# A change to a kernel

A Trainium2 kernel in raw Bass. Each change is traced through the code before it is run; then its result is given, and at the end why.

## The inputs

From the reference program:

~~~python
kernel_name = 'mk_gnn_ffn_d1_gnn_r8_e6b54f'
_drawn_inputs = setup_inputs
def setup_inputs(seed: int=0):
    np.random.seed(seed)
    _w = jnp.asarray
    def _rec_inputs():
        import jax
        import jax.numpy as jnp
        _gk = jax.random.key(seed)
        x = -0.0006008 + 1.001 * jax.random.normal(jax.random.fold_in(_gk, 1), (6250, 256), jnp.float32)
        src = jax.random.randint(jax.random.fold_in(_gk, 2), (100000,), 0, 6250, jnp.int32)
        dst = jax.random.randint(jax.random.fold_in(_gk, 3), (100000,), 0, 6250, jnp.int32)
        _o = jnp.argsort(dst, stable=True)
        src = src[_o]
        dst = dst[_o]
        return (x, src, dst)
    x, src, dst = _rec_inputs()
    def _L0_gnn_setup():
        import jax, jax.numpy as jnp
        import numpy as np
        N_NODES = 1250
        N_EDGES = 40000
        D_IN = 256
        D_OUT = 256
        key = jax.random.key(seed)
        k1, k2, k3, k4 = jax.random.split(key, 4)
        x = jax.random.normal(k1, (N_NODES, D_IN), dtype=jnp.float32)
        edge_index = jax.random.randint(k2, (2, N_EDGES), 0, N_NODES, dtype=jnp.int64)
        weight = jax.random.normal(k3, (2 * D_IN, D_OUT), dtype=jnp.float32) / np.sqrt(2 * D_IN)
        bias = jax.random.normal(k4, (D_OUT,), dtype=jnp.float32)
        return {'x': x, 'edge_index': edge_index, 'weight': weight, 'bias': bias}
    _L0_gnn_all = _L0_gnn_setup()
    _L0_gnn_in = {k: v for k, v in _L0_gnn_all.items() if k in ('weight', 'bias')}
    del _L0_gnn_all
    def _L0_ffn_setup():
        import math
        import jax, jax.numpy as jnp
        import numpy as np
        CAPACITY_FACTOR = 1.25
        key = jax.random.key(seed)
        ks = jax.random.split(key, 5)
        B, L, D, F, E = (8, 1024, 256, 1024, 8)
        h = jax.random.normal(ks[0], (B, L, D), dtype=jnp.float32)
        gate_w = jax.random.normal(ks[1], (D, E), dtype=jnp.float32) * 0.02
        gate_b = jnp.zeros((E,), dtype=jnp.float32)
        w1 = jax.random.normal(ks[2], (E, D, F), dtype=jnp.float32) * (1.0 / math.sqrt(D))
        b1 = jnp.zeros((E, F), dtype=jnp.float32)
        w2 = jax.random.normal(ks[3], (E, F, D), dtype=jnp.float32) * (1.0 / math.sqrt(F))
        b2 = jnp.zeros((E, D), dtype=jnp.float32)
        return {'h': h, 'gate_w': gate_w, 'gate_b': gate_b, 'w1': w1, 'b1': b1, 'w2': w2, 'b2': b2}
    _L0_ffn_all = _L0_ffn_setup()
    _L0_ffn_in = {k: v for k, v in _L0_ffn_all.items() if k in ('gate_w', 'gate_b', 'w1', 'b1', 'w2', 'b2')}
    del _L0_ffn_all
    return {'x': x, 'src': src, 'dst': dst, 'L0_gnn_weight': _L0_gnn_in['weight'], 'L0_gnn_bias': _L0_gnn_in['bias'], 'L0_ffn_gate_w': _L0_ffn_in['gate_w'], 'L0_ffn_gate_b': _L0_ffn_in['gate_b'], 'L0_ffn_w1': _L0_ffn_in['w1'], 'L0_ffn_b1': _L0_ffn_in['b1'], 'L0_ffn_w2': _L0_ffn_in['w2'], 'L0_ffn_b2': _L0_ffn_in['b2']}
def setup_inputs(seed=0):
    import zlib
    import numpy as np
    out = dict(_drawn_inputs(seed))
    spreads = {'L0_ffn_gate_b': (0.0, 0.1), 'L0_ffn_b1': (0.0, 0.8), 'L0_ffn_b2': (0.0, 0.8)}
    factors = {}
    for name, (base, spread) in spreads.items():
        noise = np.random.default_rng([zlib.crc32(name.encode()), seed]).standard_normal(out[name].shape)
        drawn = base * np.exp(spread * noise) if base else spread * noise
        out[name] = jnp.asarray(drawn.astype(out[name].dtype))
    for name, factor in factors.items():
        out[name] = (out[name] * factor).astype(out[name].dtype)
    return out
~~~

## The kernel

This version passes the check below. Parts that the changes do not touch are left out, as marked.

~~~python
import numpy as np
import concourse.bass as bass
from concourse import mybir
from contextlib import ExitStack
FP32 = mybir.dt.float32
BF16 = mybir.dt.bfloat16
I32 = mybir.dt.int32
I16 = mybir.dt.int16
ALU = mybir.AluOpType
ACT = mybir.ActivationFunctionType
AX = mybir.AxisListType.X
P = 128
N = 6250
D = 256
E_EDGES = 100000
NB = -(-N // P)
LAST = N - (NB - 1) * P
TQ = 4
QE = TQ * P
QH = 98
NQ = 2 * QH
QS = 4
# ... lines 23 to 25 left out
GN = 32
GB = P // GN
# ... lines 28 to 31 left out
NG = NB // XG
EX = 8
# ... lines 34 to 38 left out
SLOTS = CH * P
# ... lines 40 to 42 left out
AW = D + 1
TRIPS = NQ // QS
# ... lines 45 to 55 left out
def gnn_moe_layer(nc, x, src, dst, gnn_w, gnn_b, gate_w, gate_b, w1, b1, w2, b2, out):
    ds = bass.ds
# ... lines 58 to 61 left out
    with ctx:
# ... lines 63 to 66 left out
        def sem(name):
            return ctx.enter_context(nc.semaphore(name))
        w1_sb = sb("w1_sb", [P, KD, EX * F], FP32)
        w2_sb = sb("w2_sb", [P, JF, EX * D], FP32)
        acc = sb("acc", [P, NB * AW], FP32)
        ring = sb("ring", [P, 2 * TQ, AW], FP32)
        dst_t = sb("dst_t", [P, NQ + 1, TQ], I16)
        src_t = sb("src_t", [P, NQ + 2, TQ], I16)
        idx = sb("idx", [P, QS * TQ], I32)
# ... lines 76 to 80 left out
        block0 = sb("block0", [P, NB], FP32)
        node_id = sb("node_id", [P, NB], FP32)
# ... lines 83 to 86 left out
        off1 = sb("off1", [P, NB], FP32)
        rstd1 = sb("rstd1", [P, NB], FP32)
# ... lines 89 to 93 left out
        qtab = sb("qtab", [1, NQ + 1, 2], I16)
        mask = sb("mask", [P, 2, GB], FP32)
# ... lines 96 to 148 left out
        qsf = carve(w2_flat, at + 10 * QE + 40, 2)
        vmax = carve(w2_flat, at + 10 * QE + 42, 1)[0:1, :]
        tabs = [carve(w2_flat, at + 10 * QE + 48 + i * 2 * TABW, 2 * TABW)[0:1, :] for i in range(4)]
        one_row = carve(w2_flat, at + 10 * QE + 48 + 8 * TABW, P)[0:1, :]
        ps_q = [pb(f"ps_q{i}", [P, 512]) for i in range(2)]
        ps_a = pb("ps_a", [P, 4, P])
        ps_b = pb("ps_b", [P, 512])
        ps_y = pb("ps_y", [P, 512])
        ps_h = pb("ps_h", [P, 512])
        ps_t = pb("ps_t", [P, JF, P])
        stage_clear = sem("stage_clear")
        stage_in = sem("stage_in")
        const_in = sem("const_in")
        b1_in = sem("b1_in")
        consts = sem("consts")
        pool_step = sem("pool_step")
        pool_turn = sem("pool_turn")
        sp_turn = sem("sp_turn")
        xin_in = [sem(f"xin_in{g}") for g in range(NG)]
        xin_rest = sem("xin_rest")
        var1_ready = sem("var1_ready")
        ln1_ready = sem("ln1_ready")
        rstd_ready = sem("rstd_ready")
        xn_dve = sem("xn_dve")
        acc_clear = sem("acc_clear")
        filler = sem("filler")
        xn_act = sem("xn_act")
        fill_out = sem("fill_out")
        tail_in = sem("tail_in")
        xn_out = sem("xn_out")
        stage_f = sem("stage_f")
        edges_t = sem("edges_t")
        edges_copied = sem("edges_copied")
        qblocks = sem("qblocks")
        qrow = sem("qrow")
        qbase = sem("qbase")
        dst_folded = sem("dst_folded")
        extra_idx = sem("extra_idx")
        extra_in = sem("extra_in")
        extra_sel = sem("extra_sel")
        extra_visit = sem("extra_visit")
        extra_added = sem("extra_added")
        qtab_ready = sem("qtab_ready")
        weights_in = sem("weights_in")
        idx_ready = sem("idx_ready")
# ... lines 194 to 199 stand in the diff
        valid_ready = sem("valid_ready")
        xb_in = sem("xb_in")
        xb_free = sem("xb_free")
        cat_ready = sem("cat_ready")
        cat_ps = sem("cat_ps")
        catt_ready = sem("catt_ready")
        z_ready = sem("z_ready")
        norm_ready = sem("norm_ready")
        x1_ready = sem("x1_ready")
        var2_ready = sem("var2_ready")
        stat2_ready = sem("stat2_ready")
        deg_ready = sem("deg_ready")
        ln2_ready = sem("ln2_ready")
        xl_ready = sem("xl_ready")
        xl_ps = sem("xl_ps")
        xlt_ready = sem("xlt_ready")
        logit_ps = sem("logit_ps")
        logit_ready = sem("logit_ready")
        exp_ready = sem("exp_ready")
        hot_ready = sem("hot_ready")
        count_ps = sem("count_ps")
        row_ready = sem("row_ready")
        x1_out = sem("x1_out")
        disp_out = sem("disp_out")
        code_ready = sem("code_ready")
        ends_ready = sem("ends_ready")
        xs_in = sem("xs_in")
        ys_in = sem("ys_in")
        bias_ready = sem("bias_ready")
        xc_ready = sem("xc_ready")
        xc_ps = sem("xc_ps")
        xct_ready = sem("xct_ready")
        hid_ps = sem("hid_ps")
        hid_ready = sem("hid_ready")
        hidt_ps = sem("hidt_ps")
        hidt_ready = sem("hidt_ready")
        y_ready = sem("y_ready")
        y_read = sem("y_read")
        res_ready = sem("res_ready")
        res_out = sem("res_out")
        res_kept = sem("res_kept")
        replay_in = [sem(f"replay_in{s}") for s in range(NRB)]
        replay_out = [sem(f"replay_out{s}") for s in range(NRB)]
        block = ctx.enter_context(nc.Block())
        def late_slot(t):
            return t - LATE
        @block.sync
        def _(sp):
            def load_x(g):
# ... lines 249 to 254 left out
                if g == NG - 1:
                    for lo, hi in ((0, LASTA), (LASTA, LAST)):
                        sp.dma_start(xin[g][lo:hi, (XG - 1) * D:XG * D], x[(NB - 1) * P + lo:(NB - 1) * P + hi, :]
                                     ).then_inc(xin_in[g], 16)
            def store_xn(g):
# ... lines 260 to 262 left out
                if g == NG - 1:
                    for lo, hi in ((0, LASTA), (LASTA, LAST)):
                        sp.dma_start(xn_d[(NB - 1) * P + lo:(NB - 1) * P + hi, :],
# ... lines 266 to 289 left out
            sp.sem_inc(sp_turn, 1)
# ... lines 291 to 301 left out
            blk, blk2 = sp.alloc_register("node_block"), sp.alloc_register("next_node_block")
            code = [sp.alloc_register(n) for n in ("chunk_row", "chunk_expert")]
            last, end, t_reg = (sp.alloc_register(n) for n in ("last_node_slot", "chunk_end", "slot"))
            def next_block(t, known):
                if known is None:
                    sp.load([blk2], ntab[0:1, ds(t, 1)])
                    return sp.snap(sp.snap(blk2, min_val=0, max_val=NB - 2) * P)
# ... lines 309 to 314 left out
            def load_xs(u):
                sp.sem_inc(sp_turn, 1)
                sp.load(code, ctab[0:1, ds(u, 1), :])
                sp.dma_start(xs[:, :], disp_d[ds(sp.snap(code[0], min_val=0, max_val=EX * SLOTS), P), :]
                             ).then_inc(xs_in, 16)
            def keep_result(u):
                sp.wait_ge(res_ready, u + 1)
                sp.sem_inc(sp_turn, 1)
                sp.dma_start(res_d[ds(u * P, P), :], ys[:, :]).then_inc(res_kept, 16)
            def load_ys(u, kept=False):
                sp.load(code, ctab[0:1, ds(u, 1), :])
                first = sp.snap(code[0], min_val=0, max_val=EX * SLOTS)
                e = sp.snap(code[1], min_val=0, max_val=EX - 1)
# ... lines 328 to 331 left out
                sp.dma_start(ys[:, :], disp_d[ds(first, P), :]).then_inc(ys_in, 16)
# ... lines 333 to 336 left out
            def next_rows_in(t, u, prev=True):
                sp.wait_ge(code_ready, u + 2)
                if prev:
                    sp.sem_inc(sp_turn, 1)
# ... lines 341 to 343 left out
            def trip(t, node=True, chunk=True, known=None, rows=P, next_known=None, next_rows=P, next_node=True,
# ... lines 345 to 349 left out
                if node:
                    if known is None:
                        sp.load([blk], ntab[0:1, ds(t, 1)])
                    b = sp.snap(sp.snap(blk, min_val=0, max_val=NB - 2) * P) if known is None else known * P
# ... lines 354 to 357 left out
                if chunk:
                    sp.wait_ge(xc_ready, u + 1)
                    sp.sem_inc(sp_turn, 1)
# ... lines 361 to 364 left out
            sp.sem_inc(sp_turn, 1)
# ... lines 366 to 368 left out
            with sp.Fori(0, EX - 1) as t:
                trip(t, chunk=False, weights=True)
                sp.wait_ge(disp_out, 16 * (t + 1))
                sp.sem_inc(sp_turn, 1)
# ... lines 373 to 377 left out
            with sp.Fori(0, PAIRS) as u:
# ... lines 379 to 383 left out
                sp.sem_inc(sp_turn, 1)
                next_rows_in(u * 2 + (C0 + 1), u)
            sp.load([last], ends[0:1, 0:1])
            sp.reg_mov(t_reg, TRIPS)
            with sp.While(lambda: sp.snap(t_reg) + 1 < sp.snap(last)):
                trip(sp.snap(t_reg, min_val=TRIPS, max_val=TABW - 4))
                sp.reg_add(t_reg, t_reg, 1)
            trip(sp.snap(t_reg, min_val=TRIPS, max_val=TABW - 4), next_known=NB - 1, next_rows=LAST)
            sp.reg_add(t_reg, t_reg, 1)
            trip(sp.snap(t_reg, min_val=TRIPS, max_val=TABW - 3), known=NB - 1, rows=LAST, next_node=False)
            sp.reg_add(t_reg, t_reg, 1)
            trip(sp.snap(t_reg, min_val=TRIPS, max_val=TABW - 2), node=False)
# ... lines 396 to 399 left out
            sp.sem_inc(sp_turn, 1)
            sp.load([end], ends[0:1, 1:2])
            with sp.While(lambda: sp.snap(t_reg) < sp.snap(end)):
                trip(sp.snap(t_reg, min_val=TRIPS, max_val=NSLOTS - 3), node=False, prev=False)
# ... lines 404 to 406 left out
            sp.sem_inc(sp_turn, 1)
        @block.gpsimd
        def _(pool):
# ... lines 410 to 422 left out
            pool.memset(ring[:, :, D:AW], 1.0).then_inc(pool_step, 1)
# ... lines 424 to 439 left out
            pool.memset(mask[:, 0, :], 1.0)
            pool.memset(mask[:, 1, :], 0.0).then_inc(pool_step, 1)
            pool.wait_ge(pool_step, 2)
            for g in range(1, GB):
                pool.memset(mask[0:g * GN, 0, g:g + 1], 0.0)
                pool.memset(mask[0:g * GN, 1, g:g + 1], 1.0)
            pool.iota(lane[:, :], [[1, P]], base=0, channel_multiplier=0, allow_small_or_imprecise_dtypes=True)
            pool.iota(block0[:, :], [[P, NB]], base=0, channel_multiplier=0, allow_small_or_imprecise_dtypes=True)
            pool.iota(node_id[:, :], [[P, NB]], base=0, channel_multiplier=1, allow_small_or_imprecise_dtypes=True)
# ... lines 449 to 463 left out
            for h in range(2):
# ... lines 465 to 470 left out
                pool.tensor_tensor(full, full, low, ALU.add).then_inc(dst_folded, 1)
            pool.wait_ge(xn_out, 16 * (NG + 2))
            last, end, t_reg = (pool.alloc_register(n) for n in ("last_node_slot", "chunk_end", "slot"))
            def extra_windows():
                v, v_end = (pool.alloc_register(m) for m in ("window", "window_end"))
                pool.wait_ge(qtab_ready, 1)
                pool.sem_inc(pool_turn, 1)
                pool.load([v_end], ends[0:1, 2:3])
                pool.reg_mov(v, 1)
                with pool.While(lambda: pool.snap(v) < pool.snap(v_end)):
                    with pool.Fori(0, NQ) as q:
                        pool.wait_ge(extra_idx, q + 1)
                        pool.sem_inc(pool_turn, 1)
# ... lines 484 to 487 left out
                    pool.reg_mov(v, v_end)
            extra_windows()
            def gather(t, k, j):
                if j == 0 and k % 2 == 0:
                    pool.wait_ge(idx_ready, t * 2 + (k // 2 + 1))
                pool.wait_ge(ring_free, (t * QS + k) * TQ + j + 1)
                pool.sem_inc(pool_turn, 1)
# ... lines 495 to 498 left out
            def dispatch(t, rows=P, fill=False):
                pool.wait_ge(x1_out, 16)
                if fill:
                    pool.sem_inc(pool_turn, 1)
                    pool.wait_ge(fill_out, 16 * (t + 1))
                    pool.sem_inc(pool_turn, 1)
                pool.wait_ge(row_ready, t + 1)
                pool.sem_inc(pool_turn, 1)
# ... lines 507 to 509 left out
            def results(t):
                pool.wait_ge(res_ready, late_slot(t) + 1)
                pool.sem_inc(pool_turn, 1)
# ... lines 513 to 520 left out
            def replay(r):
                s, use = r % NRB, r // NRB
                pool.wait_ge(replay_in[s], 16 * (use + 1))
                pool.sem_inc(pool_turn, 1)
# ... lines 525 to 527 left out
            def replays(part):
                for r in range(REPLAYS[part - 1] if part else 0, REPLAYS[part]):
# ... lines 530 to 541 left out
            with pool.Fori(0, EX) as t:
                for k in range(1, QS):
# ... lines 544 to 546 left out
            with pool.Fori(EX, TRIPS - 1) as t:
                for k in range(1, QS):
# ... lines 549 to 551 left out
            for k in range(1, QS):
                quad(TRIPS - 1, k)
            scatters(TRIPS - 1, chunk=False)
            pool.wait_ge(ring_free, 2 * TQ + NQ * TQ)
# ... lines 556 to 560 left out
            pool.reg_mov(t_reg, TRIPS)
            with pool.While(lambda: pool.snap(t_reg) + 1 < pool.snap(last)):
                scatters(pool.snap(t_reg))
                pool.reg_add(t_reg, t_reg, 1)
            for part, rows in ((1, P), (2, P), (3, LAST)):
                scatters(pool.snap(t_reg), rows=rows)
                pool.reg_add(t_reg, t_reg, 1)
                replays(part)
            pool.wait_ge(ends_ready, 1)
            pool.sem_inc(pool_turn, 1)
            pool.load([end], ends[0:1, 1:2])
            with pool.While(lambda: pool.snap(t_reg) < pool.snap(end)):
# ... lines 573 to 579 left out
        def _(act):
            def rsqrt_start(to, of, tmp, plus=0.0):
                act.activation(tmp, of, ACT.Ln, bias=plus)
                act.drain()
                return act.activation(to, tmp, ACT.Exp, scale=-0.5)
            act.preload_act_table_set("natural_log_exp_and_others")
            act.wait_ge(consts, 1)
            def rstd_start(first, groups):
                lo, hi = first * XG, (first + groups) * XG
                act.wait_ge(var1_ready, first + groups)
# ... lines 590 to 592 left out
            for m, to in enumerate((src_t, dst_t)):
                for h, ps in enumerate((ps_a, ps_t)):
                    act.wait_ge(edges_t, 2 * m + h + 1)
                    act.activation(to[:, h * QH:(h + 1) * QH, :].rearrange("p q j -> p j q"),
# ... lines 597 to 608 left out
            def gather_rows(t, half):
                act.activation(idx[:, half * 2 * TQ:(half + 1) * 2 * TQ].rearrange("p (q j) -> p q j", j=TQ),
                               src_t[:, ds(t * QS + half * 2, 2), :], ACT.Copy).then_inc(idx_ready, 1)
            def extra_windows():
                v, v_end = (act.alloc_register(m) for m in ("window", "window_end"))
                act.wait_ge(qtab_ready, 1)
                act.load([v_end], ends[0:1, 2:3])
                act.reg_mov(v, 1)
                with act.While(lambda: act.snap(v) < act.snap(v_end)):
                    with act.Fori(0, NQ) as q:
# ... lines 619 to 621 left out
                    act.wait_ge(extra_added, NQ + 1)
                    act.reg_mov(v, v_end)
# ... lines 624 to 626 left out
            blk = act.alloc_register("node_block")
            code = [act.alloc_register(n) for n in ("chunk_row", "chunk_expert")]
            last, end, t_reg = (act.alloc_register(n) for n in ("last_node_slot", "chunk_end", "slot"))
            def prepare_node(t, known=None):
                if known is None:
                    act.load([blk], ntab[0:1, ds(t, 1)])
                    known = act.snap(blk, min_val=0, max_val=NB - 2)
# ... lines 634 to 637 left out
                act.activation(cat[:, D:2 * D], acc[:, ds(known * AW, D)], ACT.Identity, scale=sm[:, 21:22]
                               ).then_inc(cat_ready, 1)
            def late_trip(t, node=True, prev=True, next_node=True, next_known=None):
# ... lines 641 to 652 left out
                e = act.snap(code[1], min_val=0, max_val=EX - 1)
# ... lines 654 to 660 left out
                hidden(c, 1, ps_q[0])
# ... lines 662 to 711 left out
            def trip(t, up=None, next_known=None):
# ... lines 713 to 715 left out
                if up is not None:
# ... lines 717 to 719 left out
                    e = act.snap(code[1], min_val=0, max_val=EX - 1)
# ... lines 721 to 728 left out
                act.wait_ge(ring_free, (t * QS + 2) * TQ + 2 * TQ)
# ... lines 730 to 747 left out
            act.reg_mov(t_reg, TRIPS)
            with act.While(lambda: act.snap(t_reg) + 1 < act.snap(last)):
                late_trip(act.snap(t_reg, min_val=TRIPS, max_val=TABW - 4))
                act.reg_add(t_reg, t_reg, 1)
            late_trip(act.snap(t_reg, min_val=TRIPS, max_val=TABW - 3), next_known=NB - 1)
            act.reg_add(t_reg, t_reg, 1)
            late_trip(act.snap(t_reg, min_val=TRIPS, max_val=TABW - 2), next_node=False)
            act.reg_add(t_reg, t_reg, 1)
            late_trip(act.snap(t_reg, min_val=TRIPS, max_val=TABW - 1), node=False)
# ... lines 757 to 759 left out
            with act.While(lambda: act.snap(t_reg) < act.snap(end)):
                late_trip(act.snap(t_reg, min_val=TRIPS, max_val=NSLOTS - 1), node=False, prev=False)
# ... lines 762 to 764 left out
        def _(pe):
            pe.sem_inc(ring_free, 2 * TQ)
            pe.sem_inc(xl_ps, 1)
            pe.sem_inc(y_ready, 1)
            pe.sem_inc(visit_done, 1)
            pe.wait_ge(consts, 1)
            pe.wait_ge(stage_f, 1)
            for m, staged in enumerate((src_f, dst_f)):
                for h, ps in enumerate((ps_a, ps_t)):
                    if m:
                        pe.wait_ge(edges_copied, h + 1)
                        pe.wait_ge(dst_folded, h + 1)
                    for j in range(TQ):
                        last = pe.transpose(ps[:, j, 0:QH], staged[0:QH, h * QE + j * P:h * QE + (j + 1) * P],
                                            ident[0:QH, 0:QH])
                    last.then_inc(edges_t, 1)
            pe.wait_ge(b1_in, 16)
            pe.wait_ge(edges_copied, 3)
            pe.transpose(ps_a[:, 0, 0:EX * JF], b1_r, ident[0:EX * JF, 0:EX * JF]).then_inc(edges_t, 1)
            pe.wait_ge(qblocks, 1)
            for m in range(6):
                to = ps_b[0:1, m * QH:(m + 1) * QH] if m < 4 else ps_h[0:1, (m - 4) * QH:(m - 3) * QH]
                last = pe.matmul(to, qmf[0:QH, m:m + 1], ident[0:QH, 0:QH],
                                 start=True, stop=True)
            last.then_inc(qrow, 1)
            pe.wait_ge(vrow, 1)
            pe.matmul(ps_b[:, 0:TABW], one_row[:, 0:P], tabs[3][:, 0:TABW], start=True, stop=True
                      ).then_inc(valid_ps, 1)
            code = [pe.alloc_register(m) for m in ("chunk_row", "chunk_expert")]
            last, end, t_reg = (pe.alloc_register(m) for m in ("last_node_slot", "chunk_end", "slot"))
            pe.wait_ge(qtab_ready, 2)
            def extra_windows():
                v, v_end, i = (pe.alloc_register(m) for m in ("window", "window_end", "extra"))
                pe.load([v_end], ends[0:1, 2:3])
                pe.reg_mov(v, 1)
                pe.reg_mov(i, 1)
                with pe.While(lambda: pe.snap(v) < pe.snap(v_end)):
                    with pe.Fori(0, NQ) as q:
                        pe.reg_mov(v, 1)
                        with pe.While(lambda: pe.snap(v) < pe.snap(v_end)):
                            pe.wait_ge(extra_sel, pe.snap(i))
                            pe.wait_ge(extra_in, 16 * TQ * (q + 1))
                            for j in range(TQ):
                                mm = pe.matmul(ps_q[0][:, 0:AW], sel[:, 0, j, :], ring[:, j, 0:AW],
                                               start=(j == 0), stop=(j == TQ - 1))
                            mm.then_inc(extra_visit, 1)
                            pe.reg_add(i, i, 1)
                            pe.reg_add(v, v, 1)
            extra_windows()
# ... lines 814 to 819 stand in the diff
                                   start=(j == 0), stop=(j == TQ - 1), skip_group_check=True)
                    mm.then_inc(ring_free, 1)
                    if j == TQ - 1:
                        pe.matmul(ps[:, AW + 1:AW + 2], ones[:, :], ones[:, 0:1], start=True, stop=True,
                                  skip_group_check=True).then_inc(visit_done, 1)
                    if j < len(between):
                        between[j]()
            def trip(t, u=None, quads=True, node=True, prev=True, up_half=False, down_half=False, rows=P):
                chunk = not quads
                u = late_slot(t) if u is None else u
                c = u + 1
                def load_expert():
                    pe.load(code, ctab[0:1, ds(u, 1), :])
                def expert():
                    return pe.snap(code[1], min_val=0, max_val=EX - 1)
                def cat_transposes():
                    pe.wait_ge(cat_ready, t + 1)
                    for k in range(2 * KD):
                        last_ = pe.transpose(ps_a[:, k, :], cat[:, k * P:(k + 1) * P], ident[:, :])
                    last_.then_inc(cat_ps, 1)
                def xc_transposes():
                    pe.wait_ge(xc_ready, c)
                    for k in range(KD):
                        last_ = pe.transpose(ps_t[:, k, :], hid[:, k * P:(k + 1) * P], ident[:, :])
                    last_.then_inc(xc_ps, 1)
                def linear(h):
                    if h == 0:
                        pe.wait_ge(catt_ready, t + 1)
                    for k in (2 * h, 2 * h + 1):
                        last_ = pe.matmul(ps_a[:, 0:KD, :], cat_t[:, k, :], gw_sb[:, k, :],
                                          start=(k == 0), stop=(k == 2 * KD - 1))
                    if h == 1:
                        last_.then_inc(z_ready, 1)
                def up(h):
                    if h == 0:
                        pe.wait_ge(xct_ready, c)
                    elif quads:
                        pe.wait_ge(hid_ready, 2 * c - 1)
                    to = ps_q[0] if h and not quads else ps_h
                    for k in range(KD):
                        last_ = pe.matmul(to[:, :], xc_t[:, k, :],
                                          w1_sb[:, k, ds(expert() * F + h * 512, 512)],
                                          start=(k == 0), stop=(k == KD - 1))
                    last_.then_inc(hid_ps, 1)
                def hid_transposes(h):
# ... lines 865 to 916 left out
                if quads:
                    for k in range(QS):
# ... lines 919 to 931 left out
            pe.reg_mov(t_reg, TRIPS)
            with pe.While(lambda: pe.snap(t_reg) < pe.snap(last) + 1):
                trip(pe.snap(t_reg, min_val=TRIPS, max_val=TABW - 2), quads=False)
                pe.reg_add(t_reg, t_reg, 1)
            trip(pe.snap(t_reg, min_val=TRIPS, max_val=TABW - 1), quads=False, node=False, rows=LAST)
# ... lines 937 to 939 left out
            with pe.While(lambda: pe.snap(t_reg) < pe.snap(end)):
                trip(pe.snap(t_reg, min_val=TRIPS, max_val=NSLOTS - 1), quads=False, node=False, prev=False)
                pe.reg_add(t_reg, t_reg, 1)
        @block.vector
        def _(dve):
            dve.sem_inc(extra_added, 1)
            def edge_lists():
                dve.memset(src_t[:, NQ:NQ + 2, :], 0)
                dve.memset(dst_t[:, NQ:NQ + 1, :], PAD_DST)
                dve.memset(ps_q[1][:, 0:AW], 0.0)
# ... lines 950 to 965 left out
            def quad_windows():
                dve.tensor_copy(qb[0:QH, :], qgi[0:QH, :])
                dve.tensor_tensor(qsf[0:QH, :], qfirst[0:QH, :], qlo[0:QH, :], ALU.add)
# ... lines 969 to 978 left out
            def quad_table():
                dve.wait_ge(qrow, 1)
                dve.memset(qtab[0:1, NQ:NQ + 1, :], 0)
                dve.tensor_reduce(vmax, ps_h[0:1, 0:NQ], AX, ALU.max)
                dve.tensor_copy(qtab[0:1, 0:NQ, :].rearrange("o q m -> o m q"),
                                ps_b[0:1, 0:4 * QH].rearrange("o (m q) -> o m q", m=2))
                dve.drain()
                dve.tensor_scalar(ends[:, 2:3], vmax, 1.0, None, ALU.add).then_inc(qtab_ready, 1)
            def slot_tables():
                count, ta, tb, tc = tabs
                dve.memset(ta[:, :], float(NB))
                dve.drain()
                dve.tensor_reduce(ta[:, 0:TRIPS], ps_b[0:1, 0:NQ].rearrange("o (u k) -> o u k", k=QS), AX, ALU.min)
# ... lines 992 to 1015 left out
                dve.tensor_tensor(other[:, 1:TABW], cur[:, 0:TABW - 1], count[:, 0:TABW - 1], ALU.add)
                dve.drain()
                dve.tensor_copy(ntab[:, :], other[:, 0:TABW])
                dve.tensor_scalar(last_f[:, :], other[:, TRIPS + 1:TRIPS + 2], -1.0, float(TRIPS + NB), ALU.mult, ALU.add)
# ... lines 1020 to 1044 left out
            def rstds(first, groups):
                lo, hi = first * XG, (first + groups) * XG
                var, mean, r, tmp = mv1[:, 2 * lo + 1:2 * hi:2], mv1[:, 2 * lo:2 * hi:2], nt1[:, lo:hi], ln1[:, lo:hi]
                dve.wait_ge(ln1_ready, first // 2 + 1)
                dve.scalar_tensor_tensor(out=tmp, in0=var, scalar=EPS, in1=r, op0=ALU.add, op1=ALU.mult)
                dve.drain()
                dve.tensor_tensor(tmp, tmp, r, ALU.mult)
                dve.drain()
                dve.tensor_scalar(tmp, tmp, -0.5, 1.5, ALU.mult, ALU.add)
                dve.drain()
                dve.tensor_tensor(rstd1[:, lo:hi], tmp, r, ALU.mult)
                dve.drain()
                dve.scalar_tensor_tensor(out=off1[:, lo:hi], in0=mean, scalar=-1.0, in1=rstd1[:, lo:hi],
                                         op0=ALU.mult, op1=ALU.mult).then_inc(rstd_ready, 1)
            def normal(g):
                for b in range(XA, XG):
                    c = g * XG + b
                    xn = dve.tensor_scalar(xin[g][:, b * D:(b + 1) * D], xin[g][:, b * D:(b + 1) * D],
                                           mv1[:, 2 * c:2 * c + 1], rstd1[:, c:c + 1], ALU.subtract, ALU.mult)
                xn.then_inc(xn_dve, 1)
            dve.memset(dst_i[ROWSA:QH, QE:2 * QE], PAD_DST)
            dve.memset(src_i[ROWSA:QH, QE:2 * QE], 0).then_inc(stage_clear, 1)
            dve.memset(acc[:, :], 0.0)
            stats(0)
            edge_lists()
            stats(1)
            rstds(0, 2)
            for g in range(NG):
                normal(g)
                if g + 2 < NG:
                    stats(g + 2)
                if g == 1:
                    quad_windows()
                if g % 2 and g + 1 < NG:
                    rstds(g + 1, min(2, NG - g - 1))
                if g == 3:
                    quad_table()
            dve.drain()
            dve.wait_ge(consts, 1)
            dve.wait_ge(edges_copied, 5)
            def selection(q, s, window):
                return dve.scalar_tensor_tensor(
                    out=sel[:, s, :, :], in0=lane[:, :].rearrange("p (j m) -> p j m", j=1).to_broadcast((P, TQ, P)),
                    scalar=block0[:, ds(window, 1)],
                    in1=dst_t[:, ds(q, 1), :].rearrange("p q j -> p (q j)").rearrange("p (j m) -> p j m", m=1)
                    .to_broadcast((P, TQ, P)),
                    op0=ALU.add, op1=ALU.is_equal)
            def add_part(sums, part, b, first):
                to = acc[:, ds(b * AW, AW)]
                dve.scalar_tensor_tensor(out=to, in0=sums[:, 0:AW], scalar=mask[:, part, ds(first, 1)], in1=to,
                                         op0=ALU.mult, op1=ALU.add)
            slot_tables()
            dve.drain()
            pending = [[dve.alloc_register(f"first_block{i}"), dve.alloc_register(f"first_group{i}")] for i in range(2)]
            blk = dve.alloc_register("node_block")
            last, end, t_reg = (dve.alloc_register(m) for m in ("last_node_slot", "chunk_end", "slot"))
            def extra_windows():
                v, v_end, i, b = (dve.alloc_register(m) for m in ("window", "window_end", "extra", "window_block"))
                first, group = pending[0]
                dve.load([v_end], ends[0:1, 2:3])
                dve.reg_mov(v, 1)
                dve.reg_mov(i, 1)
                with dve.While(lambda: dve.snap(v) < dve.snap(v_end)):
                    with dve.Fori(0, NQ) as q:
                        dve.load(pending[0], qtab[0:1, ds(q, 1), :])
                        dve.reg_mov(v, 1)
                        with dve.While(lambda: dve.snap(v) < dve.snap(v_end)):
                            visits = dve.snap(i)
                            selection(q, 0, dve.snap(v, min_val=0, max_val=NB - 1)).then_inc(extra_sel, 1)
                            dve.wait_ge(extra_visit, visits)
                            dve.tensor_copy(sent[:, 0:AW], ps_q[0][:, 0:AW])
                            dve.drain()
                            for part in range(2):
                                dve.reg_add(b, first, v)
                                dve.reg_add(b, b, part)
                                with dve.While(lambda: dve.snap(b) < NB):
                                    add_part(sent, part, dve.snap(b, min_val=0, max_val=NB - 1),
                                             dve.snap(group, min_val=0, max_val=GB - 1))
                                    dve.reg_add(b, b, NB)
                            dve.drain()
                            dve.reg_add(i, i, 1)
                            dve.reg_add(v, v, 1)
                        dve.drain().then_inc(extra_added, 1)
            def add(s):
                first, group = pending[s]
                b = dve.snap(first, min_val=0, max_val=NB - 1)
                add_part(ps_q[s], 0, b, dve.snap(group, min_val=0, max_val=GB - 1))
                with dve.While(lambda: dve.snap(group) > 0):
                    add_part(ps_q[s], 1, dve.snap(dve.snap(first) + 1, min_val=0, max_val=NB - 1),
                             dve.snap(group, min_val=0, max_val=GB - 1))
                    dve.reg_mov(group, 0)
            def turn(t, k):
                s = (k + 1) % 2
                dve.drain()
# ... lines 1139 to 1146 stand in the diff
                    dve.load([blk], ntab[0:1, ds(t, 1)])
                    return dve.snap(blk, min_val=0, max_val=NB - 2)
                return known
            def prepare_node(t, known=None):
                c = block_of(t, known)
                def s0():
                    dve.tensor_scalar(sm[:, 21:22], acc[:, ds(c * AW + D, 1)], 1.0, None, ALU.max)
                def s1():
                    dve.reciprocal(sm[:, 21:22], sm[:, 21:22]).then_inc(deg_ready, 1)
                return [s0, s1]
            def chains(*steps):
                steps = [list(c) for c in steps if c]
                for r in range(max([len(c) for c in steps], default=0)):
                    if r:
                        dve.drain()
                    for c in steps:
                        if r < len(c):
                            c[r]()
            def nothing():
                pass
            def finish_row(t):
                def s0():
                    dve.wait_ge(count_ps, t + 1)
                    dve.tensor_tensor(g8[:, 6, :], ps_b[:, D:D + EX], seen[:, :], ALU.add)
                    dve.tensor_scalar(sm[:, 24:25], sm[:, 19:20], float(-SLOTS), float((EX + RV) * SLOTS - 1),
                                      ALU.mult, ALU.add)
                def s1():
                    dve.tensor_tensor(g8[:, 6, :], g8[:, 6, :], hot[:, :], ALU.mult)
                    dve.tensor_tensor(seen[:, :], ps_b[:, D + EX:D + 2 * EX], seen[:, :], ALU.add)
                def s2():
                    dve.tensor_reduce(sm[:, 22:23], g8[:, 6, :], AX, ALU.max)
                    dve.wait_ge(exp_ready, t + 1)
                    dve.reciprocal(sent[:, C_GATE:C_GATE + 1], sm[:, 17:18])
                def s3():
                    dve.tensor_scalar(sm[:, 23:24], sm[:, 22:23], float(CAP), float(EX * SLOTS), ALU.is_gt, ALU.mult)
                    dve.tensor_tensor(sm[:, 24:25], sm[:, 22:23], sm[:, 24:25], ALU.add)
                def s4():
                    dve.tensor_tensor(slot[:, :], sm[:, 23:24], sm[:, 24:25], ALU.add).then_inc(row_ready, 1)
                return [s0, s1, s2, s3, s4]
            def new_row(t, known):
                def s0():
                    dve.wait_ge(norm_ready, t + 1)
                    dve.wait_ge(exp_ready, t + 1)
                    dve.wait_ge(x1_out, 16 * (t + 1))
                    dve.scalar_tensor_tensor(out=row[:, 0:D], in0=ps_a[:, 0:KD, :].rearrange("p k d -> p (k d)"),
                                             scalar=sm[:, 6:7], in1=xb[:, :],
                                             op0=ALU.mult, op1=ALU.add).then_inc(xb_free, 1)
                    dve.tensor_copy(row[:, C_NODE:C_NODE + 1], node_id[:, ds(known, 1)])
                def s1():
                    dve.tensor_tensor(row[:, 0:D], row[:, 0:D], gb_sb[:, :], ALU.add).then_inc(x1_ready, 1)
# ... lines 1197 to 1200 left out
                def s4():
                    dve.tensor_scalar(sm[:, 10:11], sm[:, 9:10], EPS, None, ALU.add)
                return [s0, s1, s2, s3, s4]
            def normalise_row(t):
# ... lines 1205 to 1209 left out
                def s1():
                    dve.tensor_scalar(sm[:, 13:14], sm[:, 13:14], -0.5, 1.5, ALU.mult, ALU.add)
# ... lines 1212 to 1233 left out
            def choose(u, whole=True):
# ... lines 1235 to 1241 left out
                def top_up():
                    dve.tensor_tensor(have, have, full, ALU.add)
# ... lines 1244 to 1251 left out
                def s4():
                    dve.tensor_tensor(take, hit, taken[:, :], ALU.mult)
                    dve.tensor_scalar(ctab[0:1, ds(u + 1, 1), 1], sm[0:1, 28:29], float(EX), None, ALU.add)
                def s5():
                    dve.tensor_reduce(sm[0:1, 29:30], take, AX, ALU.max)
                    dve.scalar_tensor_tensor(out=taken[:, :], in0=hit, scalar=float(P), in1=taken[:, :],
                                             op0=ALU.mult, op1=ALU.add)
                def s6():
                    dve.scalar_tensor_tensor(out=sm[0:1, 30:31], in0=sm[0:1, 27:28], scalar=float(-SLOTS),
                                             in1=sm[0:1, 29:30], op0=ALU.mult, op1=ALU.add)
                def s7():
                    dve.tensor_scalar(ctab[0:1, ds(u + 1, 1), 0], sm[0:1, 30:31], float(EX * SLOTS), None, ALU.add)
                def s8():
                    dve.sem_inc(code_ready, 1)
                return [s0] + ([top_up] if whole else []) + [s1, s2, s3, s4, s5, s6, s7, s8]
            def result(u, t=None):
                c = u + 1
                y, keep, lim = b2_b, cat[:, 0:D], cat[:, D:2 * D]
                def s0():
# ... lines 1271 to 1274 left out
                    dve.scalar_tensor_tensor(out=y[:, :], in0=ps_y[:, 0:D], scalar=ys[:, C_GATE:C_GATE + 1],
                                             in1=b2_b[:, :], op0=ALU.mult, op1=ALU.add).then_inc(y_read, 1)
                def s2():
                    dve.tensor_scalar(lim, y[:, :], -1e4, 1e4, ALU.max, ALU.min)
                    dve.tensor_tensor(keep, y[:, :], y[:, :], ALU.is_equal)
                def s3():
                    dve.tensor_tensor(lim, lim, keep, ALU.mult)
                def s4():
                    dve.tensor_scalar(keep.bitcast(I32), y[:, :], 0.0, 0.0, ALU.mult, ALU.is_equal)
                def s5():
                    dve.copy_predicated(lim, keep.bitcast(I32), y[:, :])
                    dve.tensor_copy(ys[:, C_NODE:C_NODE + 1].bitcast(I32), ys[:, C_NODE:C_NODE + 1])
                def s6():
                    dve.tensor_tensor(ys[:, 0:D], lim, ys[:, 0:D], ALU.add)
                def s7():
                    dve.sem_inc(res_ready, 1)
                return [s0, s2, s3, s4, s5, s6, s7]
            def trip(t, pick=None, take=None):
                known = dve.snap(blk, min_val=0, max_val=NB - 2)
                picks = [] if pick is None else choose(pick)
                turn(t, 0)
                chains(route(t), picks[:5])
                turn(t, 1)
                chains([] if take is None else result(take, t), picks[5:])
                turn(t, 2)
                chains(new_row(t, known), finish_row(t))
                turn(t, 3)
                dve.drain()
                chains(prepare_node(t + 1), normalise_row(t))
            def late_trip(t, known=None, node=True, prev=True, next_node=True, next_known=None):
                u = late_slot(t)
                if known is None:
                    known = dve.snap(blk, min_val=0, max_val=NB - 2)
                chains(route(t) if prev else [], choose(u, whole=prev))
                chains(result(u, t if node else None), finish_row(t) if prev else [])
                chains(new_row(t, known) if node else [])
                if node:
                    dve.drain()
                    chains(normalise_row(t))
                    if next_node:
                        chains(prepare_node(t + 1, next_known))
            extra_windows()
            dve.wait_ge(const_in, 16 * 4)
            chains(prepare_node(0))
            dve.reg_mov(pending[1][0], 0)
# ... lines 1320 to 1325 stand in the diff
                trip(t, pick=-1)
            with dve.Fori(0, PAIRS) as u:
                trip(u * 2 + C0, take=u)
                trip(u * 2 + (C0 + 1), pick=u)
            dve.drain()
            dve.wait_ge(visit_done, NQ + 1)
            add((NQ - 1) % 2)
            dve.drain()
            dve.load([last], ends[0:1, 0:1])
            dve.reg_mov(t_reg, TRIPS)
            with dve.While(lambda: dve.snap(t_reg) + 1 < dve.snap(last)):
                late_trip(dve.snap(t_reg, min_val=TRIPS, max_val=TABW - 4))
                dve.reg_add(t_reg, t_reg, 1)
            late_trip(dve.snap(t_reg, min_val=TRIPS, max_val=TABW - 4), next_known=NB - 1)
            dve.reg_add(t_reg, t_reg, 1)
            late_trip(dve.snap(t_reg, min_val=TRIPS, max_val=TABW - 3), known=NB - 1, next_node=False)
            dve.reg_add(t_reg, t_reg, 1)
            late_trip(dve.snap(t_reg, min_val=TRIPS, max_val=TABW - 2), node=False)
            dve.reg_add(t_reg, t_reg, 1)
            dve.drain()
            dve.tensor_scalar(g8[0:1, 4, :], seen[0:1, :], float(CAP), float(P - 1), ALU.min, ALU.add)
            dve.drain()
            dve.tensor_copy(left_i, g8[0:1, 4, :])
            dve.drain()
            dve.tensor_scalar(left_i, left_i, 7, None, ALU.logical_shift_right)
            dve.drain()
            dve.tensor_copy(g8[0:1, 5, :], left_i)
            dve.drain()
            dve.scalar_tensor_tensor(out=g8[0:1, 7, :], in0=taken[:, :], scalar=-1.0 / P, in1=g8[0:1, 5, :],
                                     op0=ALU.mult, op1=ALU.add)
            dve.drain()
            dve.tensor_reduce(sm[0:1, 27:28], g8[0:1, 7, :], AX, ALU.add)
            dve.drain()
            dve.scalar_tensor_tensor(out=sm[0:1, 28:29], in0=sm[0:1, 27:28], scalar=3.0, in1=last_f[:, :],
                                     op0=ALU.add, op1=ALU.add)
            dve.drain()
            dve.tensor_copy(ends[0:1, 1:2], sm[0:1, 28:29])
            dve.drain().then_inc(ends_ready, 1)
            dve.load([end], ends[0:1, 1:2])
            with dve.While(lambda: dve.snap(t_reg) < dve.snap(end)):
                late_trip(dve.snap(t_reg, min_val=TRIPS, max_val=NSLOTS - 4), node=False, prev=False)
                dve.reg_add(t_reg, t_reg, 1)
            chains(result(late_slot(dve.snap(t_reg))))
_INS = ["x", "src", "dst", "L0_gnn_weight", "L0_gnn_bias", "L0_ffn_gate_w", "L0_ffn_gate_b",
        "L0_ffn_w1", "L0_ffn_b1", "L0_ffn_w2", "L0_ffn_b2"]
def kernel(**inputs):
    import concourse.bacc as _bacc
    from concourse.bass_utils import run_bass_kernel_spmd as _run
    nc = _bacc.Bacc("TRN2", target_bir_lowering=False, num_devices=1, dynamic_dma_scratch_size=2048)
    arrays, args = {}, []
    for name in _INS:
        a = np.ascontiguousarray(inputs[name])
        arrays[f"in_{name}"] = a
        args.append(nc.dram_tensor(f"in_{name}", a.shape, mybir.dt.from_np(a.dtype), kind="ExternalInput").ap())
# ... lines 1380 to 1383 left out
~~~

## The check

Each version is built for the chip and then run in the instruction-level simulator with its race detector on. The run must end, and the outputs must be finite and agree with the reference within bounds. A version can fail by a data race, a semaphore race, a deadlock, NaN or inf, wrong values, a read of memory that it has not written, or a refusal by the build. The simulator fills memory that was never written with NaN and refuses most reads of bytes that still belong to an earlier tile. The race detector takes semaphore waits and drains, with what follows from them, as order. Queue order serves between TensorE's matmuls and transposes, except in the row-tile case below; on another engine it does not order a compute instruction's write after an earlier compute instruction's read, whatever the distance. It also counts as data races, when nothing orders them, two engines on one PSUM bank and 32-partition quadrant, reads included; two matmuls from different row tiles of one tiling mode into one bank and quadrant; and two Pool instructions in which different Q7 cores both read or both write the same 16 partitions, the cores being counted from each operand's start partition. A wait on an engine's compute instruction covers its earlier compute instructions. Most reads of SBUF or PSUM bytes last written under another tensor's name are refused, padding included.

## Change 1, to the kernel above

~~~diff
--- before.py
+++ after.py
@@ -194,6 +194,7 @@
         gathered = [sem(f"gathered{s}") for s in range(2 * TQ)]
         ring_free = sem("ring_free")
         sel_ready = sem("sel_ready")
+        sum_read = sem("sum_read")
         visit_done = sem("visit_done")
         vrow = sem("vrow")
         valid_ps = sem("valid_ps")
@@ -814,6 +815,7 @@
             def quad(t, k, between):
                 ps = ps_q[k % 2]
                 pe.wait_ge(sel_ready, t * QS + k + 1)
+                pe.wait_ge(sum_read, t * QS + k + 1)
                 for j in range(TQ):
                     pe.wait_ge(gathered[(k % 2) * TQ + j], 16 * (2 * t + k // 2 + 1))
                     mm = pe.matmul(ps[:, 0:AW], sel[:, k % 2, j, :], ring[:, (k % 2) * TQ + j, 0:AW],
@@ -1139,8 +1141,9 @@
                 if k == 0:
                     dve.wait_ge(cat_ready, t + 1)
                 dve.wait_ge(visit_done, t * QS + k + 1)
+                selection(dve.snap(t * QS + k + 1, min_val=0, max_val=NQ), s, 0).then_inc(sel_ready, 1)
                 add(s)
-                selection(dve.snap(t * QS + k + 1, min_val=0, max_val=NQ), s, 0).then_inc(sel_ready, 1)
+                dve.sem_inc(sum_read, 1)
                 dve.load(pending[s], qtab[0:1, ds(t * QS + k + 1, 1), :])
             def block_of(t, known):
                 if known is None:
@@ -1320,6 +1323,7 @@
             dve.reg_mov(pending[1][1], 0)
             dve.load(pending[0], qtab[0:1, 0:1, :])
             selection(0, 0, 0).then_inc(sel_ready, 1)
+            dve.sem_inc(sum_read, 1)
             with dve.Fori(0, EX) as t:
                 trip(t)
             with dve.Fori(EX, C0) as t:
~~~

### Trace

1. The diff in order:
   - Hunk 1 adds one semaphore, `sum_read`.
   - Hunk 2 adds `pe.wait_ge(sum_read, t * QS + k + 1)` in `quad`, ahead of the matmuls into `ps_q[k % 2]`.
   - Hunk 3, in `turn`, moves `selection(...)` with its `sel_ready` increment ahead of `add(s)`, and puts `dve.sem_inc(sum_read, 1)` after `add(s)`. It touches `sel[:, s]`, `ps_q[s]`, `acc` and `mask`.
   - Hunk 4 adds one `dve.sem_inc(sum_read, 1)` after `selection(0, 0, 0)`.

2. Semaphore budget. One name joins a list of roughly a hundred, and the Trainium skill's overview gives 256 per NeuronCore. The exact total rests on left-out constants such as `XG` and `NRB`, but growth is one. No fault is visible.

3. Counts. Let q = t*4 + k, with NQ = 196 and TRIPS = 49. Before the trips `sel_ready` = 1 and `sum_read` = 1. Turn q raises each to q+2.
   - Quad 0 needs 1 and 1, met by the priming pair.
   - Quad 1 needs 2 and 2, met by turn 0.
   - Quad 100 needs 101, met by turn 99.
   - Quad 195 needs 196, met by turn 194. Turn 195 makes 197, unused by any quad.

   Turn q waits `visit_done >= q`. `pe.sem_inc(visit_done, 1)` primes it, so value q means quad q-2 is certainly finished, not quad q-1.

4. That corrects the slot reading. Turn 0 waits for `visit_done` 0, already true. Turn 1 waits for 1, which the priming increment alone meets unless the left-out lines matter. The tail, however, waits `visit_done >= NQ + 1` = 197 before `add((NQ - 1) % 2)`: 196 quads plus the priming increment. So after quad r the value is r+2, and turn q adding quad q-1 would need q+1. The `visit_done` wait in `turn` reads `t * QS + k + 1`, which is q+1, so the "q" of step 3 was wrong. At turn 0 the priming 1 suffices; at turn 1 the value 2 means quad 0 is done; at turn 195 the value 196 means quad 194 is done. Hence `add(s)` with s = (k+1)%2 reads quad q-1's bank.

5. Is the early selection safe for `sel[:, s]`? Selection q+1 overwrites the slot that quad q-1 read. The `visit_done` increment sits on the last TensorE matmul of quad q-1, and matmuls complete in program order. The wait on it precedes the selection, so write-after-read is closed. Index q+1 reaches 196 at most, the padding entry of `dst_t`, which has NQ+1 entries.

6. Does anything deadlock? The DVE increment of `sum_read` in turn q waits only on quad q-1 and on `cat_ready` at k = 0, as before. Quad q+1 needs turn q, the same shape as the old `sel_ready` dependency. No new cycle appears.

7. Who now orders `add(s)` against quad q+1? Turn q's add reads `ps_q[(q-1)%2]`; quad q+1 writes `ps_q[(q+1)%2]`, the same bank on all partitions. Earlier, selection q+1 came after the add and its completion increment covered the add. Now `sel_ready` rides on the selection in front of `add(s)`, so it covers nothing of the add. In the printed lines the only remaining candidate is `sum_read`.

8. Does `dve.sem_inc(sum_read, 1)` signal that the add finished? It is a standalone semaphore instruction. The Trainium skill's PSUM page puts semaphore ops among the sequencer-only instructions, which wait only for earlier instructions to be dispatched, not completed; it asks for the increment on the producing instruction or on a drain. Between `scalar_tensor_tensor` in `add_part` and the `sem_inc` stand only a While on register `group` and a `reg_mov`, all sequencer work. The `dve.drain()` of `turn` stands before the add.

9. Comparison with two other DVE uses: `sem_inc(code_ready, 1)` in s8 and `sem_inc(res_ready, 1)` in s7 come after the drain that `chains` issues between rounds. The new one has none.

10. First concrete case, turn 0: selection(1) raises `sel_ready` to 2; `add(1)` starts reading `ps_q[1][:, 0:257]`; `sum_read` becomes 2 without its completion. Quad 1 passes both waits; its `gathered` waits concern Pool DMAs into `ring`, not the add. Its `start=True` matmul writes `ps_q[1]`. Nothing orders that write after the DVE read. The same holds in turn 100 with quad 101, and wherever group > 0 a second `add_part` lengthens the window. The left-out `between` work cannot be shown to wait on the add.

11. Priming increment: quad 0 writes `ps_q[0]`. Earlier DVE reads of it in `extra_windows` are followed by drains, and selection(0)'s completion covers them. Closed. `acc` for `prepare_node` is guarded by the explicit drain after `turn(t, 3)`; the next turn also starts with a drain. Closed.

12. One fault stands: the DVE read in `add(s)` against the TensorE write of quad q+1 in one PSUM bank, unordered from the first trip. The counts add up, so no hang is expected, and each semaphore has its single stream of increments. The race detector is expected to report an unordered PSUM access before any value comparison.

Verdict before the run: it fails with a data race (chance of passing: 6 in 100).

### Result

The version failed with a data race.

~~~text
PsumBankConflict: PSUM bank conflict (core 0): PE WRITE(ps_q1) and the earlier DVE READ(ps_q1) both use PSUM bank 1, partitions 0-31, and nothing orders them: the earlier instruction is DVE instruction #199 and engine PE is only synchronized with DVE instructions through #198.
Prior Instruction I-4184 : DVE TensorScalarPtr out=[dt.float32@acc_set:R[DVE_tmp_4182][[12593, 128], [1, 257]]] in=[dt.float32@ps_q1_set:[[512, 128], [1, 257]], dt.float32@mask_set:R[DVE_tmp_4187][[8, 128], [1, 1]], dt.float32@acc_set:R[DVE_tmp_4182][[12593, 128], [1, 257]]] op0=AluOpType.mult reverse0=False op1=AluOpType.add reverse1=False apply_transpose=False is_tensor_scalar_addr=False is_scalar_tensor_tensor=True is_tensor_tensor_scan=False negate_second_output=False 
Current Instruction I-2822 :  PE Matmult wait:S[gathered4]>=R[PE_tmp_2793] out=[dt.float32@ps_q1_set:[[512, 128], [1, 257]]] in=[dt.float32@ring_set+1028:[[2056, 128], [1, 257]], dt.float32@sel_set+512:[[1024, 128], [1, 128]]] start_tensor_calc=True stop_tensor_calc=False tile_size=(128, 128) tile_position=(0, 0)  update:S[ring_free]++1
~~~

## Trying a fix

Steps 7 and 8 found this: the message's PE write of `ps_q1`, with quad 1's matmul, meets DVE #199, the `scalar_tensor_tensor` of `add(s)`, while PE is synchronized only through #198. The increment of `sum_read` has to ride on a drain behind the whole add.

~~~diff
--- before.py
+++ after.py
@@ -1144,5 +1144,5 @@
                 selection(dve.snap(t * QS + k + 1, min_val=0, max_val=NQ), s, 0).then_inc(sel_ready, 1)
                 add(s)
-                dve.sem_inc(sum_read, 1)
+                dve.drain().then_inc(sum_read, 1)
                 dve.load(pending[s], qtab[0:1, ds(t * QS + k + 1, 1), :])
             def block_of(t, known):
~~~

The drain completes only after both possible `add_part` reads, so the `sum_read` wait of quad q+1 now covers them, and selection still comes first. The counts stay q+2 after turn q, raised by one engine in order, as with `extra_added`. The priming increment needs no drain, since `sel_ready` covers the earlier reads. The drain waits on no semaphore, so no cycle arises. The remaining risk lies in left-out lines that relied on the old order. Chance of passing: 93 in 100.

The patched version passed the check.

The run confirms that the drain orders `add(s)` before the reuse of its bank and that the counts hold, in the simulator only (not run on a chip). It cures the fault and keeps the early selection. No other printed place needs the same repair. The try says "with quad 1's matmul"; the message names only an odd quad (`gathered4`). Its "has to ride on a drain" is too strict: `chains` puts a drain in front of the standalone increment of `res_ready`, and the kernel passes with it.

## Why change 1 failed

The deciding rule is on the PSUM page of the Trainium skill: semaphore ops wait only for the dispatch of earlier instructions, not their completion. In the passing kernel `selection` came after `add(s)`, so its completion covered the read. The same page says that a TensorE write and a VectorE read in one bank and quadrant at once raise `PSUM_COLLISION` and return wrong data, so a chip is exposed too (not run).

The trace in hindsight. The forecast before the first run was right; steps 7 and 8 decided it.

Step 3 is false in "Turn q waits `visit_done >= q`"; the code waits q+1. Step 4 is false in "Turn 0 waits for `visit_done` 0" and in "Turn 1 waits for 1"; they wait for 1 and for 2. Step 4 goes on to correct these and step 3's slip.

Step 8 is false in "stand only a While on register `group` and a `reg_mov`, all sequencer work": with `group` above 0 the While also holds a second `add_part`, as step 10 says. The conclusion survives, and the drain of the patched version stands behind both reads.

The failing run settles step 10's doubt about the `between` work for the reported pair: nothing there ordered the read.

To carry over. When an engine instruction that carried a completion increment is moved ahead of a read, check that the semaphore now guarding the reuse of the bank or bytes read is incremented on the completion of the last reading instruction, of a later compute instruction of that engine, or of a drain behind it. A standalone `sem_inc` needs a wait that covers the read, or an explicit drain, between the read and itself.
